# Two conditioned mixture-of-experts layers with token dispatch and shared experts

A Trainium2 kernel in raw Bass, and a series of changes to it. Each change is traced through the code, then its result is given.

The kernel issues its own instruction stream for each engine and orders the streams by counted semaphores. In layer 0, gpsimd scatters token rows into `rows0`. The block loops then load `blk_x`, run the gate, up and down matmuls, and scatter results to `back0`. In layer 1, a skewed loop over `NG` groups of `G` = 4 token tiles adds the residual, applies the conditioning network, and ranks tokens per expert in rounds through `rank1` and `first_slots`. The ranked rows go to `rows1`, and a loop over `NQ` row groups runs the experts with weights split into high and low parts by `split_weights`. `Fori` bodies are written once, so their waits carry run-time counts computed from `it`.

## The inputs

The reference program's inputs, by name, type and shape:

~~~text
x: float32 [128, 32, 128]
itok_B_0_15: int32 [128]
itok_B_0_8: int32 [128]
L0_cond_weights: float32 [16, 128, 128]
L0_cond_b: float32 [16, 128]
L0_ffn_w_router: float32 [16, 128]
L0_ffn_gate_up_proj: float32 [16, 128, 512]
L0_ffn_down_proj: float32 [16, 256, 128]
L0_ffn_w_gate: float32 [256, 128]
L0_ffn_w_up: float32 [256, 128]
L0_ffn_w_down: float32 [128, 256]
L1_cond_W1: float32 [10, 128, 32]
L1_cond_b1: float32 [10, 32]
L1_cond_W2: float32 [10, 32, 128]
L1_cond_b2: float32 [10, 128]
L1_cond_gamma: float32 [10, 128]
L1_cond_beta: float32 [10, 128]
L1_ffn_router_w: float32 [128, 8]
L1_ffn_w1: float32 [8, 128, 512]
L1_ffn_b1: float32 [8, 512]
L1_ffn_w2: float32 [8, 512, 128]
L1_ffn_b2: float32 [8, 128]
L1_ffn_sw1: float32 [128, 512]
L1_ffn_sb1: float32 [512]
L1_ffn_sw2: float32 [512, 128]
L1_ffn_sb2: float32 [128]
~~~

## The kernel

This version passes the check below. Parts that the changes do not touch are left out, as marked.

~~~python
import concourse.bass as bass
from concourse import mybir
from contextlib import ExitStack
def adaln_moe_two_layers(
    nc: bass.Bass,
    x: bass.AP,
    subj: bass.AP,
    lang: bass.AP,
    c0_w: bass.AP,
    c0_b: bass.AP,
    f0_router: bass.AP,
    f0_gate_up: bass.AP,
    f0_down: bass.AP,
    f0_sh_gate: bass.AP,
    f0_sh_up: bass.AP,
    f0_sh_down: bass.AP,
    c1_w1: bass.AP,
    c1_b1: bass.AP,
    c1_w2: bass.AP,
    c1_b2: bass.AP,
    c1_gamma: bass.AP,
    c1_beta: bass.AP,
# ... lines 23 to 32 left out
):
# ... lines 34 to 37 left out
    ALU = mybir.AluOpType
    ACT = mybir.ActivationFunctionType
    AX = mybir.AxisListType
    ds = bass.ds
    P = 128
    T, H = x.shape
    B = subj.shape[1]
    S = T // B
    NSUB = c0_w.shape[0]
# ... lines 47 to 49 left out
    NLANG = c1_b2.shape[0]
    A = c1_w1.shape[1] // NLANG
    E1, _, F1 = f1_w1.shape
    C1 = F1 // P
    TOP_K = 2
    CAP = min(max(4, -(-TOP_K * 5 * T // (4 * E1))), T)
    SHARED_SCALE = 0.1
    LN_EPS = 1e-5
    BIG = 2.0 ** 120
    TINY = 1.1920929e-07
    NT = T // P
    G = 4
    NG = NT // G
    GB = G * P // S
    GP = G * P
    QB = P // S
    NBLK = NT + E0 - 1
    NBLKP = -(-NBLK // 4) * 4
    U = 2
    UP = U * P
    GPE = CAP // UP
    NQ = E1 * GPE
    ROW = H + 1
    FAR = 65536
    DROP = 16384
    HID = NLANG * A
    NCH = -(-HID // P)
    TAIL = HID - (NCH - 1) * P
    LASTK = TAIL + NLANG
    KROWS = [P] * (NCH - 1) + [LASTK]
    assert CAP % UP == 0 and TAIL % 32 == 0 and NG % 2 == 0 and E1 % 2 == 0 and GPE % 2 == 1
    rows0 = nc.dram_tensor("rows0", (NBLKP * P, ROW), fp32).ap()
    back0 = nc.dram_tensor("back0", (T, H), fp32).ap()
    rows1 = nc.dram_tensor("rows1", (E1 * CAP, ROW), fp32).ap()
    back1 = nc.dram_tensor("back1", (TOP_K * T, H), fp32).ap()
# ... lines 85 to 91 left out
    with ctx:
        def sb(name, shape, dt=fp32):
            return ctx.enter_context(nc.sbuf_tensor(name, shape, dt))
        def sem(name):
            return ctx.enter_context(nc.semaphore(name))
# ... lines 97 to 129 left out
        NX = GPE
        GX = 4 * F1
        grp_x = [w_gu[:, GX + k * U * ROW:GX + (k + 1) * U * ROW].rearrange("p (u r) -> p u r", r=ROW)
                 for k in range(NX)]
        FX = GX + NX * U * ROW
        back = [[a[:, o + g * GP:o + (g + 1) * GP].rearrange("p (i h) -> p i h", h=H) for g in range(NG)]
                for a, o in ((w_dn, 0), (w_gu, FX))]
        w1h = [sb(f"w1h{k}", [P, F1], fp32r) for k in range(2)]
        w1l = [sb(f"w1l{k}", [P, F1], fp32r) for k in range(2)]
        b1r = [sb(f"b1r{k}", [P, C1]) for k in range(2)]
        b2r = [sb(f"b2r{k}", [P, H]) for k in range(2)]
        blk_x = [sb(f"blk_x{s}", [P, ROW]) for s in range(4)]
        blk_y = [sb(f"blk_y{s}", [P, H]) for s in range(4)]
        blk_i = [sb(f"blk_i{s}", [P, 1], i32) for s in range(4)]
        blk_xT = [sb(f"blk_xT{k}", [P, P]) for k in range(2)]
        blk_s = [sb(f"blk_s{k}", [P, F0]) for k in range(2)]
        blk_a = [sb(f"blk_a{k}", [P, F0]) for k in range(2)]
        blk_aT = [sb(f"blk_aT{k}", [P, F0]) for k in range(2)]
        grp_y = [sb(f"grp_y{k}", [P, U, H]) for k in range(2)]
        grp_i = [sb(f"grp_i{k}", [P, U], i32) for k in range(NX)]
# ... lines 150 to 167 left out
        RT = NT // 4
        assert RT % G == 0
        W = NT * E0
# ... lines 171 to 204 left out
        PS = [ctx.enter_context(nc.psum_tensor(f"PS{i}", [P, 512], fp32)) for i in range(8)]
# ... lines 206 to 304 left out
        o_st = sem("o_st")
        pool_turn = sem("pool_turn")
        block = ctx.enter_context(nc.Block())
        mm = nc.tensor.matmul
        def at(ap, i):
            return ap[i] if isinstance(i, int) else ap[ds(i, 1)].squeeze(0)
        def tile(buf, i):
            return buf[:, i * P:(i + 1) * P]
        @block.sync
        def _(sp):
            sp.dma_start(acc[:, 0:G, :], x_g[0]).then_inc(x_ld[0], 16)
            sp.dma_start(w0off[:, :], subj).then_inc(ld_small, 16)
            sp.dma_start(subjI[:, :], subj.partition_broadcast(NSUB)).then_inc(ld_tab, 16)
# ... lines 318 to 321 left out
            for g in range(1, NG):
                sp.dma_start(acc[:, g * G:(g + 1) * G, :], x_g[g]).then_inc(x_ld[g], 16)
            sp.dma_start(shg[:, :], f0_sh_gate).then_inc(ld_sh0, 16)
            sp.dma_start(shu[:, :], f0_sh_up).then_inc(ld_sh0, 16)
# ... lines 326 to 353 left out
            sp.dma_start(sb2[:, :], f1_sh_b2.partition_broadcast(P)).then_inc(ld_l1, 16)
            def load_block(j, s, first=False):
                if not first:
                    sp.wait_ge(e_xt, j - 3)
                    sp.wait_ge(e_ix, j - 3)
                sp.dma_start(blk_x[s][:, :], at(rows0_b, j)).then_inc(bx_ld[s], 16)
            sp.wait_ge(sc0, 16 * NT)
            for j in range(4):
# ... lines 362 to 365 left out
            for s in range(4):
                sp.wait_ge(by_st[s], 16 * (NBLKP // 4))
            for g in range(NG):
                if g >= 4:
                    sp.wait_ge(x1_done, g - 3)
                sp.dma_start(y0g[g % 4], back0_g[g]).then_inc(y0_ld[g % 4], 16)
            def load_weights(e, k, split=None):
                if split is not None:
                    sp.wait_ge(w_sp, split)
                sp.dma_start(w1r[k], at(f1_w1, e)).then_inc(w_ld[k], 16)
            def load_rest(e, k, free_at=None):
                if free_at is not None:
                    sp.wait_ge(q_oc, free_at)
                sp.dma_start(w2r[k], at(f1_w2, e).rearrange("(c p) h -> p c h", p=P)).then_inc(wb_ld[k], 16)
                sp.dma_start(b1r[k][:, :], at(f1_b1, e)).then_inc(wb_ld[k], 16)
                sp.dma_start(b2r[k][:, :], f1_b2[ds(e, 1), :].partition_broadcast(P)).then_inc(wb_ld[k], 16)
            def load_group(m, k, first=False):
                if not first:
                    sp.wait_ge(q_xt, m - (NX - 1))
                    sp.wait_ge(q_ix, m - (NX - 1))
                sp.dma_start(grp_x[k], at(rows1_q, m)).then_inc(gx_ld[k], 16)
# ... lines 387 to 392 left out
            for m in range(NX):
                load_group(m, m, first=True)
            with sp.Fori(0, E1 // 2 - 1) as it:
                for u in range(2 * GPE):
                    load_group(it * (2 * GPE) + (NX + u), u % NX)
                    if u == 0:
                        load_weights(it * 2 + 2, 0, it * 4 + 2)
                    if u == GPE:
                        load_rest(it * 2 + 2, 0, it * (2 * GPE) + GPE)
                        load_weights(it * 2 + 3, 1, it * 4 + 4)
                    if u == 2 * GPE - 1:
                        load_rest(it * 2 + 3, 1, it * (2 * GPE) + 2 * GPE)
            for m in range(NX + (E1 // 2 - 1) * 2 * GPE, NQ):
                load_group(m, m % NX)
            for k in range(2):
                sp.wait_ge(gy_st[k], 16 * U * (NQ // 2))
# ... lines 409 to 411 left out
            for g in range(NG):
                sp.wait_ge(f_ac, g + 1)
                sp.dma_start(out_g[g], acc[:, g * G:(g + 1) * G, :]).then_inc(o_st, 16)
            sp.wait_ge(o_st, 16 * NG)
        @block.gpsimd
        def _(pool):
            gp = nc.gpsimd
            gp.memset(ident[:, :], 0.0).then_inc(poolk, 1)
            pool.wait_ge(poolk, 1)
            gp.affine_select(out=ident[:, :], in_=ident[:, :], compare_op=ALU.not_equal, fill=1.0,
                             base=0, pattern=[[-1, P]], channel_multiplier=1).then_inc(poolk, 1)
            gp.memset(zrow[:, :], 0.0).then_inc(poolk, 1)
            gp.memset(tri[:, :], -1.0).then_inc(poolk, 1)
            gp.memset(ones_b[:, :], 1.0).then_inc(poolk, 1)
            gp.memset(rst[:, :], 1.0).then_inc(poolk, 1)
            gp.memset(rst1[:, :], 1.0).then_inc(poolk, 1)
            pool.wait_ge(poolk, 7)
            gp.affine_select(out=tri[:, :], in_=tri[:, :], compare_op=ALU.is_ge, fill=0.0,
                             base=0, pattern=[[-1, P]], channel_multiplier=1).then_inc(poolk, 1)
            gp.memset(rst[:, :].rearrange("p (e i) -> p e i", i=NT)[:, :, 0:1], 0.0).then_inc(poolk, 1)
            gp.memset(rst1[:, :].rearrange("p (e i) -> p e i", i=RT)[:, :, 0:1], 0.0).then_inc(poolk, 1)
            gp.iota(rowI[:, :], pattern=[[1, 1]], base=0, channel_multiplier=1).then_inc(poolk, 1)
            gp.iota(codes[:, :], pattern=[[-P, NT]], base=FAR, channel_multiplier=-1,
                    allow_small_or_imprecise_dtypes=True).then_inc(poolk, 1)
# ... lines 436 to 443 left out
            gp.iota(colL[:, HID:NCH * P], pattern=[[1, NCH * P - HID]], base=0, channel_multiplier=0,
                    allow_small_or_imprecise_dtypes=True).then_inc(poolk, 1)
            gp.memset(ones_f[:, :], 1.0).then_inc(poolk, 1)
            gp.memset(epsc[:, :], LN_EPS).then_inc(poolk, 1)
            pool.wait_ge(poolk, 19)
            gp.tensor_copy(disp[:, :, H:ROW], codes[:, :].unsqueeze(2)).then_inc(codes0, 1)
            pool.wait_ge(zero0, 16 * (NBLKP // 4))
            pool.wait_ge(slots0, 1)
            pool.wait_ge(codes0, 1)
            for t in range(NT):
                if t % G == 0:
                    pool.wait_ge(scaled, t + G)
                gp.indirect_dma_start(rows0, bass.IndirectOffsetOnAxis(ap=slot[:, 0, t:t + 1], axis=0),
                                      disp[:, t, :], None, bounds_check=NBLKP * P - 1,
                                      oob_is_err=False).then_inc(sc0, 16)
            last_token = pool.to_reg(T - 1)
            with pool.Fori(0, NBLKP // 4) as it:
                for s in range(4):
                    pool.wait_ge(e_oc, it * 4 + (s + 1))
                    pool.sem_inc(pool_turn)
                    gp.indirect_dma_start(back0, bass.IndirectOffsetOnAxis(ap=blk_i[s][:, 0:1], axis=0),
                                          blk_y[s][:, :], None, bounds_check=last_token,
                                          oob_is_err=False).then_inc(by_st[s], 16)
            pool.wait_ge(zero1, 16 * (E1 * CAP // (4 * P) + TOP_K * T // (8 * P)))
            HT = NT // 2
            for k in range(TOP_K):
                for t in range(NT):
                    if k == 0 and t % RT == 0:
                        pool.wait_ge(slots1, t // RT + 1)
                        pool.wait_ge(b_tk, (t + RT) // G)
                    if k == 1 and t == 0:
                        pool.wait_ge(slots1, NT // RT + 1)
                    gp.indirect_dma_start(rows1, bass.IndirectOffsetOnAxis(ap=slot[:, k, t:t + 1], axis=0),
                                          disp[:, t, :], None, bounds_check=E1 * CAP - 1,
                                          oob_is_err=False).then_inc(sc1[k][t // HT], 16)
                    if (k, t) in ((0, NT - 8), (1, HT - 8)):
                        h = k
                        pool.wait_ge(sc1[0][h], 16 * HT)
                        half = slice(h * HT, (h + 1) * HT)
                        gp.tensor_scalar(disp[:, half, H:ROW], codes[:, half].unsqueeze(2), float(-T), None,
                                         ALU.add).then_inc(codes1, 1)
                        pool.wait_ge(codes1, h + 1)
            last_row = pool.to_reg(TOP_K * T - 1)
            with pool.Fori(0, E1 // 2) as it:
                for v in range(2 * GPE):
                    k = v % 2
                    pool.wait_ge(q_oc, it * (2 * GPE) + (v + 1))
                    pool.sem_inc(pool_turn)
                    for u in range(U):
                        gp.indirect_dma_start(back1, bass.IndirectOffsetOnAxis(ap=grp_i[v % NX][:, u:u + 1], axis=0),
                                              grp_y[k][:, u, :], None, bounds_check=last_row,
                                              oob_is_err=False).then_inc(gy_st[k], 16)
        @block.scalar
        def _(eng):
            sc = nc.scalar
            def cp(dst, src):
                return sc.activation(dst, src, ACT.Copy)
# ... lines 501 to 503 left out
            def copy_x(n):
                eng.wait_ge(pe_xt, n + 1)
                cp(xT[n % 2][:, :], PS[0][:, :]).then_inc(xT_done, 1)
# ... lines 507 to 534 left out
            def copy_xT(j, k):
                eng.wait_ge(e_xt, j + 1)
                cp(blk_xT[k][:, :], PS[5 + k][:, 0:P]).then_inc(e_xc, 1)
            def silu(j, k):
                eng.wait_ge(e_gu, j + 1)
                sc.activation(blk_s[k][:, :], PS[k][:, 0:F0], ACT.Silu).then_inc(e_sl, 1)
            def copy_aT(j, k):
                eng.wait_ge(e_ta, j + 1)
                cp(blk_aT[k][:, :], PS[2 + k][:, 0:F0]).then_inc(e_at, 1)
            def act_stage(j, k, first=False, last=False):
                if not last:
                    copy_xT(j + 1, 1 - k)
                silu(j, k)
                if not first:
                    copy_aT(j - 1, 1 - k)
# ... lines 550 to 559 left out
            def copy_x1(n):
                eng.wait_ge(b_xt, n + 1)
                cp(xh[n % 2][:, :], PS[0][:, :]).then_inc(b_xc, 1)
            def copy_rows(m):
                eng.wait_ge(b_bt, m + 1)
                cp(disp[:, m * G:(m + 1) * G, 0:H],
                   PS[6][:, :].rearrange("p (i h) -> p i h", h=H)).then_inc(b_tk, 1)
            def shared1_silu(n):
                for c in range(C1):
                    eng.wait_ge(s_gu, C1 * n + c + 1)
                    eng.wait_ge(b_w2, NG)
                    if n >= 2:
                        eng.wait_ge(s_dn, n - 1)
                    sc.activation(act[n % 2][:, c, :], PS[c][:, :], ACT.Silu,
                                  bias=sb1[:, c:c + 1]).then_inc(s_sl, 1)
# ... lines 575 to 604 left out
            def q_copy(q, q_slot):
                eng.wait_ge(q_xt, q + 1)
                cp(xh[q_slot][:, 0:UP], PS[0][:, 0:UP]).then_inc(q_xc, 1)
            def q_silu(q, k, e, biases=None):
                if biases is not None:
                    eng.wait_ge(wb_ld[e], biases)
                for c in range(C1):
                    if c % 2 == 0:
                        eng.wait_ge(q_gu, q * (C1 // 2) + (c // 2 + 1))
                    sc.activation(act[k][:, c, 0:UP], PS[1 + k * (C1 // 2) + c // 2][:, (c % 2) * UP:(c % 2 + 1) * UP],
                                  ACT.Silu, bias=b1r[e][:, c:c + 1]).then_inc(q_sl, 1)
            def q_stage(q, b, it48=0, last=False):
                if not last:
                    q_copy(q + 1, (b + 1) % 2)
                q_silu(q, b % 2, b // GPE % 2,
                       it48 + (b // (2 * GPE) + 1) * 48 if b % GPE == 0 else None)
# ... lines 621 to 634 left out
        def _(dve):
            v = nc.vector
            chain = [0]
            def link(ins):
                chain[0] += 1
                ins.then_inc(dch, 1)
                dve.wait_ge(dch, chain[0])
            def bc(ap, shape):
                return ap.to_broadcast(shape)
            v.memset(a_w1[:, HID:NCH * P], 0.0)
            link(v.memset(w_at[:, :, :], 0))
            v.memset(a_b1[TAIL:LASTK, NCH - 1:NCH], 1.0).then_inc(dve_ready, 1)
            dve.wait_ge(ld_small, 16)
            link(v.tensor_scalar(w0off[:, :], w0off[:, :], float(H), None, ALU.mult))
            dve.wait_ge(poolk, 19)
            link(v.tensor_copy(rowF[:, :], rowI[:, :]))
            link(v.tensor_scalar(other[:, :], colL[:, :], rowF[0:NLANG, :], -BIG, ALU.not_equal, ALU.mult))
# ... lines 652 to 661 left out
            def first_max(vals, ne, keys, out, i0, n):
                shape = [P, n, ne]
                w3 = lambda a: a[:, i0 * ne:(i0 + n) * ne].rearrange("p (i e) -> p i e", e=ne)
                top, best = m1[:, i0:i0 + n], m3[:, i0:i0 + n]
                link(v.tensor_reduce(top, w3(vals), AX.X, ALU.max))
                link(v.tensor_tensor(w3(keys), w3(vals), bc(top.unsqueeze(2), shape), ALU.is_equal))
                link(v.tensor_tensor(w3(keys), w3(keys), bc(revE[:, E0 - ne:E0].unsqueeze(1), shape), ALU.mult))
                link(v.tensor_reduce(best, w3(keys), AX.X, ALU.max))
                link(v.tensor_tensor(out, w3(keys), bc(best.unsqueeze(2), shape), ALU.is_equal))
# ... lines 671 to 673 left out
            for n in range(NG + 1):
                if n >= 1:
                    m = n - 1
                    dve.wait_ge(pe_ht, n)
                    v.tensor_tensor(featT[:, m * GP:n * GP].rearrange("p (b s) -> p b s", s=S),
                                    PS[5][:, :].rearrange("p (b s) -> p b s", s=S),
                                    bc(c0bT[:, m * GB:n * GB].unsqueeze(2), [P, GB, S]),
                                    ALU.add).then_inc(hT_done, 1)
                if n < NG:
                    for b in range(2, 4):
# ... lines 684 to 692 left out
            def glu0(n):
                for c in range(C0):
                    dve.wait_ge(sil_done, C0 * n + c + 1)
                    dve.wait_ge(pe_gu, 2 * C0 * n + 2 * c + 2)
                    if n >= 2:
                        dve.wait_ge(pe_dn, n - 1)
                    v.tensor_tensor(act[n % 2][:, c, :], PS[2 * c + 1][:, :], sil[:, c, :],
                                    ALU.mult).then_inc(act_done, 1)
            def add0(n):
                dve.wait_ge(pe_dn, n + 1)
                a = acc[:, n * G:(n + 1) * G, :]
                v.tensor_tensor(a, a, PS[4][:, :].rearrange("p (i h) -> p i h", h=H), ALU.add).then_inc(acc0, 1)
            v.engine_nop().then_inc(mx0, 1)
            link(v.tensor_tensor_scan(seen[:, :], rst[:, :], mask[:, :], 0.0, ALU.mult, ALU.add))
# ... lines 707 to 723 left out
            v.tensor_scalar(w_at[:, 0:NBLKP, 0], bexp[:, :], float(F0x2), None, ALU.mult)
            v.tensor_scalar(w_at[:, 2:NBLKP + 2, 1], bexp[:, :], float(C0 * H), None, ALU.mult).then_inc(blocks0, 1)
            for n in range(1, NG + 1):
                if n < NG:
                    glu0(n)
                add0(n - 1)
            def index(j, s, turn, first=False):
                dve.wait_ge(bx_ld[s], turn * 16 + 16)
                if not first:
                    dve.wait_ge(by_st[s], turn * 16)
                v.tensor_scalar(blk_i[s][:, :], blk_x[s][:, H:ROW], -1.0, float(FAR), ALU.mult,
                                ALU.add).then_inc(e_ix, 1)
            def glu(j, k):
                dve.wait_ge(e_sl, j + 1)
                v.tensor_tensor(blk_a[k][:, :], PS[k][:, F0:F0x2], blk_s[k][:, :], ALU.mult).then_inc(e_ac, 1)
            def result(j, s):
                dve.wait_ge(e_dn, j + 1)
                v.tensor_copy(blk_y[s][:, :], PS[4 if s % 2 == 0 else 7][:, 0:H]).then_inc(e_oc, 1)
            def dve_stage(j, s, turn, first=False):
                index(j, s, turn, first)
                glu(j, s % 2)
                if not (isinstance(j, int) and j < 2):
                    result(j - 2, (s - 2) % 4)
            for j in range(4):
                dve_stage(j, j, 0, first=True)
            with dve.Fori(0, NBLKP // 4 - 1) as it:
                for s in range(4):
                    dve_stage(it * 4 + (4 + s), s, it + 1)
            for j in range(NBLKP - 2, NBLKP):
                result(j, j % 4)
            dve.wait_ge(acc0, NG)
            def residual(n):
                dve.wait_ge(y0_ld[n % 4], 16 * (n // 4 + 1))
                a = acc[:, n * G:(n + 1) * G, :]
                v.tensor_tensor(a, a, y0g[n % 4], ALU.add).then_inc(x1_done, 1)
            WE = NT * E1
            L3 = [P, NT, E1]
            def choice_slots(k, i0, n, pos):
                cols = slice(k * WE + i0 * E1, k * WE + (i0 + n) * E1)
                link(v.scalar_tensor_tensor(out=keep[:, cols], in0=pos, scalar=float(CAP), in1=mask[:, cols],
                                            op0=ALU.is_lt, op1=ALU.mult))
                link(v.tensor_tensor(et(t3[:, cols], n), et(pos, n), bc(baseE[:, :].unsqueeze(2), [P, E1, n]),
                                     ALU.add))
                if k == 0:
                    v.engine_nop().then_inc(b_rk, 1)
                link(v.tensor_tensor(t3[:, cols], t3[:, cols], keep[:, cols], ALU.mult))
                link(v.tensor_reduce(slotF[:, k, i0:i0 + n], by_t(t3[:, cols], n), AX.X, ALU.add))
                v.tensor_scalar(slot[:, k, i0:i0 + n], slotF[:, k, i0:i0 + n], float(DROP), None,
                                ALU.add).then_inc(slots1, 1)
            def first_choices(r):
                cols = slice(r * RT * E1, (r + 1) * RT * E1)
                first_max(lg, E1, t2, by_t(mask[:, cols], RT), r * RT, RT)
                link(v.tensor_tensor_scan(seen[:, cols], rst1[:, :], mask[:, cols], 0.0, ALU.mult, ALU.add))
                v.engine_nop().then_inc(mk1, 1)
            def first_slots(r):
                dve.wait_ge(pe_rank1, r + 1)
                last = et(seen[:, r * RT * E1:(r + 1) * RT * E1], RT)[:, :, RT - 1]
                if r == 0:
                    link(v.tensor_copy(before[:, :], last))
                else:
                    link(v.tensor_tensor(before[:, :], before[:, :], last, ALU.add))
                choice_slots(0, r * RT, RT, PS[7][:, WE:WE + RT * E1])
            def x1_low(n):
                dve.wait_ge(b_xc, n + 1)
                if n >= 2:
                    dve.wait_ge(b_w1, NCH * (n - 1))
                v.tensor_tensor(xl[n % 2][:, :], PS[0][:, :], xh[n % 2][:, :].bitcast(fp32),
                                ALU.subtract).then_inc(b_xl, 1)
            dve.wait_ge(ld_l1, 16 * (2 * (NCH - 1) + 8))
            link(v.tensor_copy(a_w1h[:, :], a_w1[:, :]))
            v.tensor_tensor(a_w1l[:, :], a_w1[:, :], a_w1h[:, :].bitcast(fp32), ALU.subtract).then_inc(b_ws, 1)
            residual(0)
            x1_low(0)
            residual(1)
            for n in range(NG + 3):
                if n + 1 < NG:
                    x1_low(n + 1)
                if n + 2 < NG:
                    residual(n + 2)
                if (n - 3) * G % RT == 0 and n > 3:
                    first_slots((n - 3) * G // RT - 1)
                if 1 <= n < NG + 1:
                    m = n - 1
                    k = m % 2
                    dve.wait_ge(b_w2, n)
                    dve.wait_ge(x1_done, n)
                    if m >= 2:
                        dve.wait_ge(b_nt, m - 1)
# ... lines 812 to 819 left out
                if 2 <= n < NG + 2:
                    g = n - 2
                    dve.wait_ge(b_nt, g + 1)
                    f3 = featT[:, g * GP:(g + 1) * GP].rearrange("p (b s) -> p b s", s=S)
                    link(v.tensor_tensor(f3, PS[5][:, :].rearrange("p (b s) -> p b s", s=S),
                                         bc(gamT[:, g * GB:(g + 1) * GB].unsqueeze(2), [P, GB, S]), ALU.mult))
                    v.tensor_tensor(f3, f3, bc(betT[:, g * GB:(g + 1) * GB].unsqueeze(2), [P, GB, S]),
                                    ALU.add).then_inc(b_xn, 1)
                if 1 <= n < NG + 1:
                    dve.wait_ge(b_std, n)
                    link(v.reciprocal(rstd[k][:, :], rstd[k][:, :]))
                    v.scalar_tensor_tensor(out=nmr[k][:, :], in0=mv[:, :, 0], scalar=-1.0, in1=rstd[k][:, :],
                                           op0=ALU.mult, op1=ALU.mult).then_inc(b_nb, 1)
                if n >= 3:
                    m = n - 3
# ... lines 835 to 839 left out
            def add1(n):
                dve.wait_ge(s_dn, n + 1)
                a = acc[:, n * G:(n + 1) * G, :]
                link(v.scalar_tensor_tensor(out=a, in0=PS[4][:, :].rearrange("p (i h) -> p i h", h=H),
                                            scalar=SHARED_SCALE, in1=a, op0=ALU.mult, op1=ALU.add))
                v.tensor_tensor(a, a, bc(sb2[:, :].unsqueeze(1), [P, G, H]), ALU.add).then_inc(s_ac, 1)
            link(v.tensor_reduce(m1[:, :], te(lg[:, 0:WE], E1), AX.X, ALU.max))
            v.tensor_tensor(te(t1[:, 0:WE], E1), te(lg[:, 0:WE], E1), bc(m1[:, :].unsqueeze(2), L3),
# ... lines 848 to 876 left out
            for n in range(3, NG):
                add1(n)
            def q_index(k, turn):
                dve.wait_ge(gx_ld[k], turn * 16 + 16)
                v.tensor_scalar(grp_i[k][:, :], grp_x[k][:, :, H], -1.0, float(FAR), ALU.mult,
                                ALU.add).then_inc(q_ix, 1)
            def q_low(q, k):
                dve.wait_ge(q_xc, q + 1)
                v.tensor_tensor(xl[k][:, 0:UP], PS[0][:, 0:UP], xh[k][:, 0:UP].bitcast(fp32),
                                ALU.subtract).then_inc(q_xl, 1)
            def split_weights(k, loaded, e2):
                dve.wait_ge(w_ld[k], loaded)
                v.tensor_copy(w1h[k][:, :], w1r[k]).then_inc(w_sp, 1)
                dve.wait_ge(w_sp, e2 + 1)
                v.tensor_tensor(w1l[k][:, :], w1r[k], w1h[k][:, :].bitcast(fp32), ALU.subtract).then_inc(w_sp, 1)
            def q_result(q, k, e, turn=None):
                dve.wait_ge(q_dn, q + 1)
                if turn is not None:
                    dve.wait_ge(gy_st[k], turn * (16 * U))
                v.tensor_tensor(grp_y[k][:, :, :], PS[5 + k][:, 0:UP].rearrange("p (u h) -> p u h", h=H),
                                bc(b2r[e][:, :].unsqueeze(1), [P, U, H]), ALU.add).then_inc(q_oc, 1)
            def q_stage(q, b, it2=0, itg=0, it4=0, it16=0):
                if not (isinstance(q, int) and q + 2 >= NQ):
                    q_index((b + 2) % NX, it2 + (b + 2) // NX)
                    q_low(q + 2, b % 2)
                q_result(q, b % 2, b // GPE % 2, itg + b // 2 if b >= 2 else None)
                if b % (2 * GPE) == 1:
                    split_weights(1, it16 + 16 * (b // (2 * GPE) + 1), it4 + (b // (2 * GPE) * 4 + 2))
                if b % (2 * GPE) == GPE + 1 and not (isinstance(q, int) and q + GPE >= NQ):
                    split_weights(0, it16 + 16 * (b // (2 * GPE) + 2), it4 + (b // (2 * GPE) * 4 + 4))
            split_weights(0, 16, 0)
            q_index(0, 0)
            q_index(1, 0)
            q_low(0, 0)
            q_low(1, 1)
            for q in range(2):
                q_stage(q, q)
            with dve.Fori(0, E1 // 2 - 1) as it:
                for u in range(2 * GPE):
                    q_stage(it * (2 * GPE) + (2 + u), 2 + u, it * 2, it * GPE, it * 4, it * 16)
            for q in range(2 + (E1 // 2 - 1) * 2 * GPE, NQ):
                q_stage(q, q)
            for g in range(NG):
                dve.wait_ge(fy_ld[g], 16 * TOP_K)
                for i in range(G):
                    t = g * G + i
# ... lines 923 to 926 left out
                a = acc[:, g * G:(g + 1) * G, :]
                v.tensor_tensor(a, a, back[1][g], ALU.add).then_inc(f_ac, 1)
        @block.tensor
        def _(pe):
            def tr(dst, src, k=P):
                return nc.tensor.transpose(dst, src, ident[0:k, 0:k])
            def x_in(n):
                pe.wait_ge(x_ld[n], 16)
                if n >= 1:
                    pe.wait_ge(xT_done, n)
                for i in range(G):
                    last = tr(tile(PS[0], i), acc[:, n * G + i, :])
                last.then_inc(pe_xt, 1)
# ... lines 940 to 987 left out
            def shared0_up(n):
                for c in range(C0):
                    for w, b in ((shg, 2 * c), (shu, 2 * c + 1)):
                        if n >= 1:
                            pe.wait_ge(act_done, C0 * (n - 1) + c + 1)
                        mm(PS[b][:, :], w[:, c * P:(c + 1) * P], featT[:, n * GP:(n + 1) * GP],
                           start=True, stop=True).then_inc(pe_gu, 1)
            def shared0_down(n):
                pe.wait_ge(act_done, C0 * (n + 1))
                if n >= 1:
                    pe.wait_ge(acc0, n)
                for i in range(G):
                    for c in range(C0):
                        last = mm(tile(PS[4], i), tile(act[n % 2][:, c, :], i), shd[:, c, :],
                                  start=c == 0, stop=c == C0 - 1)
                last.then_inc(pe_dn, 1)
# ... lines 1004 to 1008 left out
            mm(PS[5][:, :], tri[:, :], mask[:, :], start=True, stop=False)
            mm(PS[5][:, :], ones_b[:, :], seen[:, :], start=False, stop=True).then_inc(pe_rank0, 1)
            for n in range(1, NG):
                shared0_up(n)
                shared0_down(n - 1)
            shared0_down(NG - 1)
            def x_tr(j, s, turn, k):
                pe.wait_ge(bx_ld[s], turn * 16 + 16)
                tr(PS[5 + k][:, 0:P], blk_x[s][:, 0:H]).then_inc(e_xt, 1)
            def gate_up(j, k, off):
                pe.wait_ge(e_xc, j + 1)
                mm(PS[k][:, :], blk_xT[k][:, :], w_gu[:, ds(off, F0x2)], start=True, stop=True).then_inc(e_gu, 1)
            def a_tr(j, k):
                pe.wait_ge(e_ac, j + 1)
                for c in range(C0):
                    last = tr(tile(PS[2 + k], c), tile(blk_a[k], c))
                last.then_inc(e_ta, 1)
            def down(j, k, off, first=False):
                pe.wait_ge(e_at, j + 1)
                if not first:
                    pe.wait_ge(e_oc, j - 1)
                for c in range(C0):
                    last = mm(PS[4 if k == 0 else 7][:, 0:H], blk_aT[k][:, c * P:(c + 1) * P],
                              w_dn[:, ds(off + c * H, H)], start=c == 0, stop=c == C0 - 1)
                last.then_inc(e_dn, 1)
            def offsets(j, n):
                _, vals = nc.values_load_multi_w_load_instructions(
                    w_at[0:1, ds(j, n), :].rearrange("o j k -> o (j k)"), engines=(mybir.EngineType.PE,), min_val=0,
                    max_val=(E0 - 1) * max(F0x2, C0 * H),
                    skip_runtime_bounds_check_because="a count of at most E0 - 1, times the stride")
                return vals[0::2], [nc.s_assert_within(
                    v, 0, (E0 - 1) * C0 * H, skip_runtime_bounds_check_because="the down weights' stride")
                    for v in vals[1::2]]
            pe.wait_ge(acc0, NG)
            pe.wait_ge(blocks0, 1)
            pe.wait_ge(slots0, 1)
            pe.wait_ge(tok_done, NG)
            pe.wait_ge(ld_gu, 16)
            pe.wait_ge(ld_dn, 16)
            def pe_stages(j0, turn, offs_g, offs_d):
                for i in range(len(offs_g)):
                    j = j0 + i
                    static = isinstance(j, int)
                    if not (static and j == NBLKP - 1):
                        x_tr(j + 1, (i + 1) % 4, turn + (i + 1) // 4, (i + 1) % 2)
                    gate_up(j, i % 2, offs_g[i])
                    if not (static and j < 2):
                        down(j - 2, i % 2, offs_d[i], first=static and j < 4)
                    if not (static and j < 1):
                        a_tr(j - 1, (i + 1) % 2)
# ... lines 1059 to 1066 left out
            down(NBLKP - 1, 1, od[1])
            pe.wait_ge(e_oc, NBLKP)
            pe.wait_ge(ld_l1, 16 * (2 * (NCH - 1) + 8))
            def x1_in(n):
                pe.wait_ge(x1_done, n + 1)
                if n >= 1:
                    pe.wait_ge(b_xl, n)
                for i in range(G):
                    last = tr(tile(PS[0], i), acc[:, n * G + i, :])
                last.then_inc(b_xt, 1)
            WE = NT * E1
            def rank1(r):
                cols = slice(r * RT * E1, (r + 1) * RT * E1)
                pos = PS[7][:, WE:WE + RT * E1]
                pe.wait_ge(mk1, r + 1)
                pe.wait_ge(b_lc, (r + 1) * RT // G)
                mm(pos, tri[:, :], mask[:, cols], start=True, stop=False)
                last = mm(pos, ones_b[:, :], seen[:, cols], start=False, stop=r == 0)
                if r:
                    last = mm(pos.rearrange("p (e i) -> p e i", i=RT), ones_b[:, :],
                              before[:, :].unsqueeze(2).to_broadcast([P, E1, RT]), start=False, stop=True)
                last.then_inc(pe_rank1, 1)
            def shared1_up(n):
                for c in range(C1):
                    if n >= 1:
                        pe.wait_ge(s_sl, C1 * (n - 1) + c + 1)
                    mm(PS[c][:, :], sw1[:, c * P:(c + 1) * P], featT[:, n * GP:(n + 1) * GP],
                       start=True, stop=True).then_inc(s_gu, 1)
            pe.wait_ge(b_ws, 1)
            x1_in(0)
            for n in range(NG + 3):
# ... lines 1098 to 1104 left out
                if n < NG:
# ... lines 1106 to 1108 left out
                    for c in range(NCH):
                        cols = slice(c * P, (c + 1) * P)
                        mm(PS[1 + c][:, :], a_w1h[:, cols], xh[n % 2][:, :], start=True, stop=False)
                        mm(PS[1 + c][:, :], a_w1h[:, cols], xl[n % 2][:, :], start=False, stop=False)
                        mm(PS[1 + c][:, :], a_w1l[:, cols], xh[n % 2][:, :], start=False, stop=False)
                        mm(PS[1 + c][:, :].rearrange("p (b s) -> p b s", s=S), other[:, cols],
                           hot1b[:, n * GB:(n + 1) * GB].unsqueeze(2).to_broadcast([NLANG, GB, S]),
                           start=False, stop=True).then_inc(b_w1, 1)
                if (n - 3) * G % RT == 0 and n > 3:
                    rank1((n - 3) * G // RT - 1)
                if 1 <= n < NG + 1:
                    m = n - 1
                    pe.wait_ge(b_rl, NCH * n)
                    if m >= 1:
                        pe.wait_ge(b_var, m)
                    for i in range(G):
                        for c in range(NCH):
                            last = mm(tile(PS[4], i), tile(act[m % 2][0:KROWS[c], c, :], i),
                                      a_w2[0:KROWS[c], c, :], start=c == 0, stop=c == NCH - 1)
                    last.then_inc(b_w2, 1)
                if 2 <= n < NG + 2:
                    m = n - 2
                    pe.wait_ge(b_nm, m + 1)
                    if m >= 1:
                        pe.wait_ge(b_xn, m)
                    for i in range(G):
                        last = tr(tile(PS[5], i), nrm[m % 2][:, i, :])
# ... lines 1136 to 1151 left out
            def shared1_down(n):
                pe.wait_ge(s_sl, C1 * (n + 1))
                if n >= 1:
                    pe.wait_ge(s_ac, n)
                for i in range(G):
                    for c in range(C1):
                        last = mm(tile(PS[4], i), tile(act[n % 2][:, c, :], i), sw2[:, c, :],
                                  start=c == 0, stop=c == C1 - 1)
                last.then_inc(s_dn, 1)
# ... lines 1161 to 1167 left out
            mm(PS[5][:, 0:WE], tri[:, :], mask[:, WE:2 * WE], start=True, stop=False)
            mm(PS[5][:, 0:WE], ones_b[:, :], seen[:, WE:2 * WE], start=False, stop=True).then_inc(pe_rank1, 1)
            shared1_down(1)
            for n in range(3, NG):
                shared1_up(n)
                shared1_down(n - 1)
            shared1_down(NG - 1)
            def q_tr(k, turn):
                pe.wait_ge(gx_ld[k], turn * 16 + 16)
                for u in range(U):
                    last = tr(tile(PS[0], u), grp_x[k][:, u, 0:H])
                last.then_inc(q_xt, 1)
            def q_up(q, k, e):
                for c in range(C1):
                    y = PS[1 + k * (C1 // 2) + c // 2][:, (c % 2) * UP:(c % 2 + 1) * UP]
                    high, low = (w[e][:, c * P:(c + 1) * P] for w in (w1h, w1l))
                    mm(y, high, xh[k][:, 0:UP], start=True, stop=False)
                    mm(y, high, xl[k][:, 0:UP], start=False, stop=False)
                    last = mm(y, low, xh[k][:, 0:UP], start=False, stop=True)
                    if c % 2 == 1:
                        last.then_inc(q_gu, 1)
            def q_down(q, k, e, first=False):
                pe.wait_ge(q_sl, q * C1 + C1)
                if not first:
                    pe.wait_ge(q_oc, q - 1)
                for u in range(U):
                    for c in range(C1):
                        last = mm(PS[5 + k][:, u * P:(u + 1) * P], act[k][:, c, u * P:(u + 1) * P],
                                  w2r[e][:, c, :], start=c == 0, stop=c == C1 - 1)
                last.then_inc(q_dn, 1)
            def q_stage(q, w, e, we, k, turn, weights=None, first=False, last=False):
                pe.wait_ge(q_xl, q + 1)
                if not last:
                    q_tr(k, turn)
                if weights is not None:
                    pe.wait_ge(w_sp, weights)
                q_up(q, w, e)
                if not (isinstance(q, int) and q == 0):
                    q_down(q - 1, 1 - w, we, first=first)
            def q_args(b, it2=0, it4=0):
                return (b % 2, b // GPE % 2, (b - 1) // GPE % 2, (b + 1) % NX, it2 + (b + 1) // NX,
                        it4 + 2 * (b // GPE + 1) if b % GPE == 0 else None)
            pe.wait_ge(s_ac, NG)
            q_tr(0, 0)
            for q in range(3):
                q_stage(q, *q_args(q), first=True)
            with pe.Fori(0, E1 // 2 - 1) as it:
                for u in range(2 * GPE):
                    q_stage(it * (2 * GPE) + (3 + u), *q_args(3 + u, it * 2, it * 4))
            for q in range(3 + (E1 // 2 - 1) * 2 * GPE, NQ):
                q_stage(q, *q_args(q), last=q == NQ - 1)
            q_down(NQ - 1, (NQ - 1) % 2, (E1 - 1) % 2)
def kernel(**inputs):
    import numpy as np
    import concourse.bacc as bacc
# ... lines 1223 to 1260 left out
    args = [nc.dram_tensor(f"in_{k}", a.shape, mybir.dt.from_np(a.dtype), kind="ExternalInput").ap()
            for k, a in arrays.items()]
    res = nc.dram_tensor("out_x", (nb * ns, h), mybir.dt.float32, kind="ExternalOutput").ap()
# ... lines 1264 to 1267 left out
~~~

## The check

Each version is built for the chip and then run in the instruction-level simulator with its race detector on. The run must end, and the outputs must be finite and agree with the reference within bounds. A version can fail by a data race (a PSUM bank conflict among them), a semaphore race, a deadlock, NaN or inf, wrong values, a read of memory that it has not written, or a refusal by the build. The simulator fills memory that was never written with NaN and refuses most reads of bytes that still belong to an earlier tile.

## Change 1, to the kernel above

~~~diff
--- before.py
+++ after.py
@@ -140,7 +140,7 @@
         b2r = [sb(f"b2r{k}", [P, H]) for k in range(2)]
         blk_x = [sb(f"blk_x{s}", [P, ROW]) for s in range(4)]
         blk_y = [sb(f"blk_y{s}", [P, H]) for s in range(4)]
-        blk_i = [sb(f"blk_i{s}", [P, 1], i32) for s in range(4)]
+        blk_i = [sb(f"blk_i{s}", [P, 1], i32) for s in range(8)]
         blk_xT = [sb(f"blk_xT{k}", [P, P]) for k in range(2)]
         blk_s = [sb(f"blk_s{k}", [P, F0]) for k in range(2)]
         blk_a = [sb(f"blk_a{k}", [P, F0]) for k in range(2)]
@@ -308,6 +308,10 @@
         mm = nc.tensor.matmul
         def at(ap, i):
             return ap[i] if isinstance(i, int) else ap[ds(i, 1)].squeeze(0)
+        def residual(ops, eng, n):
+            eng.wait_ge(y0_ld[n % 4], 16 * (n // 4 + 1))
+            a = acc[:, n * G:(n + 1) * G, :]
+            ops.tensor_tensor(a, a, y0g[n % 4], ALU.add).then_inc(x1_done, 1)
         def tile(buf, i):
             return buf[:, i * P:(i + 1) * P]
         @block.sync
@@ -1114,18 +1118,20 @@
                         mm(PS[1 + c][:, :].rearrange("p (b s) -> p b s", s=S), other[:, cols],
                            hot1b[:, n * GB:(n + 1) * GB].unsqueeze(2).to_broadcast([NLANG, GB, S]),
                            start=False, stop=True).then_inc(b_w1, 1)
-                if (n - 3) * G % RT == 0 and n > 3:
-                    rank1((n - 3) * G // RT - 1)
                 if 1 <= n < NG + 1:
                     m = n - 1
                     pe.wait_ge(b_rl, NCH * n)
                     if m >= 1:
                         pe.wait_ge(b_var, m)
                     for i in range(G):
+                        if i == 2 and (n - 3) * G % RT == 0 and n > 3:
+                            rank1((n - 3) * G // RT - 1)
                         for c in range(NCH):
                             last = mm(tile(PS[4], i), tile(act[m % 2][0:KROWS[c], c, :], i),
                                       a_w2[0:KROWS[c], c, :], start=c == 0, stop=c == NCH - 1)
                     last.then_inc(b_w2, 1)
+                elif (n - 3) * G % RT == 0 and n > 3:
+                    rank1((n - 3) * G // RT - 1)
                 if 2 <= n < NG + 2:
                     m = n - 2
                     pe.wait_ge(b_nm, m + 1)
~~~

The change moves `rank1` on the tensor engine between the second and third tiles of the `PS[4]` group, raises `blk_i` to eight buffers, and defines a block-level `residual(ops, eng, n)`. Two things are to be checked: whether `rank1`, now behind the `b_rl` and `b_var` waits, still reaches `pe_rank1` without a wait cycle with `first_slots`, and whether the vector block's `residual(n)` calls resolve to its own definition.

`first_slots(r)` waits for `pe_rank1` at `r + 1` in vector iteration n, ahead of `dve.wait_ge(b_w2, n)`. Of the waits now ahead of `rank1`, `b_rl` at `NCH * n` covers hidden products through group n - 1, issued on the tensor engine in iteration n - 1. `b_var` at `m` = n - 1 covers `PS[4]` groups through n - 2. Vector iteration n - 1 already multiplies `mv` and `rstd` of group n - 2 after `b_std`. Neither count needs work behind `first_slots`, so no circle forms.

`i == 2` occurs once in four tiles, and the `elif` serves rounds whose n is past `NG`, so each round raises `pe_rank1` once. Tiles 0 and 1 have ended their accumulation, and `rank1` writes `PS[7]`. The Trainium skill, page "PSUM — Partial Sum Buffer", limits a first matmul's clearing to its own bank.

The vector function keeps its local `def residual(n)`, which shadows the block-level name, and its calls pass one argument. Layer 0 indexes `blk_i[s]` with s from 0 to 3 only.

Verdict: it passes the check.

Result: the version passed the check.

## Change 2, to the kernel above

~~~diff
--- before.py
+++ after.py
@@ -642,7 +642,6 @@
             def bc(ap, shape):
                 return ap.to_broadcast(shape)
             v.memset(a_w1[:, HID:NCH * P], 0.0)
-            link(v.memset(w_at[:, :, :], 0))
             v.memset(a_b1[TAIL:LASTK, NCH - 1:NCH], 1.0).then_inc(dve_ready, 1)
             dve.wait_ge(ld_small, 16)
             link(v.tensor_scalar(w0off[:, :], w0off[:, :], float(H), None, ALU.mult))
~~~

The change removes the linked `memset` that zeroes `w_at` at the start of the vector block. Two things are to be checked: whether every element of `w_at` that `offsets` loads is written by the two `tensor_scalar` calls before `blocks0`, and whether the `a_w1` `memset` is still ordered before its later users by `dve_ready` and the remaining `link` calls.

The two calls write `w_at[:, 0:NBLKP, 0]` and `w_at[:, 2:NBLKP + 2, 1]`. Column 1 is shifted by two rows because `pe_stages` runs `down(j - 2, ...)` beside `gate_up(j, ...)`. That leaves column 1 of rows 0 and 1, and column 0 of rows `NBLKP` and `NBLKP + 1`, covered by neither call.

`offsets(j, n)` loads `w_at[0:1, ds(j, n), :]`, both columns of each row, and separates them afterwards with `vals[0::2]` and `vals[1::2]`. The gate offset of block 0 is row 0, column 0, so the load that fetches it also reads row 0, column 1. `pe.wait_ge(blocks0, 1)` puts the load behind both calls, but neither wrote that word. `pe_stages` skips `down` for j below 2, so this value addresses nothing and a chip would not be harmed by it; the check's rule on unwritten memory is broken.

The `a_w1` `memset` does not decide: several vector instructions and `link` waits separate it from its reader `link(v.tensor_copy(a_w1h[:, :], a_w1[:, :]))` on the same engine.

Verdict: it reads memory that it has not written, or goes out of bounds.

Result: the version read memory that it had not written, or went out of bounds.

~~~text
RuntimeError: Attempt to read data for sbuf tensor w_at (id: 118) accessed memory that's partially uninitialized
~~~

## Change 3, to the kernel above

~~~diff
--- before.py
+++ after.py
@@ -913,7 +913,7 @@
                 q_stage(q, q)
             with dve.Fori(0, E1 // 2 - 1) as it:
                 for u in range(2 * GPE):
-                    q_stage(it * (2 * GPE) + (2 + u), 2 + u, it * 2, it * GPE, it * 4, it * 16)
+                    q_stage(it * (2 * GPE) + (2 + u), 2 + u, it, it * 2, it * GPE)
             for q in range(2 + (E1 // 2 - 1) * 2 * GPE, NQ):
                 q_stage(q, q)
             for g in range(NG):
~~~

The change passes `it, it * 2, it * GPE` in place of four loop-dependent arguments to the vector block's `q_stage` inside its `Fori`. Two things are to be checked: whether the three values land on the parameters of `q_stage` that need them, and whether the resulting waits on `gx_ld`, `gy_st`, `w_ld` and `w_sp` name the right counts in every iteration.

After `b`, `q_stage` declares `it2=0, itg=0, it4=0, it16=0`. The three positional values bind `it2` to `it`, `itg` to `it * 2` and `it4` to `it * GPE`, while `it16` stays 0. Every one of the four is off once `it` is 1.

Take `it` = 1, u = 0, so b = 2. `q_index` reads slot `4 % NX` for group `2 * GPE + 4`. With `NX = GPE`, that is the slot's fill number 2 + 4 // NX, counted from 0, and its load brings `gx_ld` to 16 * (3 + 4 // NX). The turn passed is 1 + 4 // NX, so the wait names 16 fewer, a count that the previous fill already met in trip 0. The sync engine's load into those `w_gu` columns can still be writing while the `tensor_scalar` reads them.

`gy_st` and `w_sp` also get wrong counts, since `GPE` is odd and equals neither 2 nor 4, and `w_ld` loses 16 per trip. `q_result` follows `q_index` within the stage, and `split_weights` first runs in a trip at b = `GPE + 1`, so the `grp_x` read comes first.

Verdict: it fails with a data race.

Result: the version failed with a data race.

~~~text
RaceCondition: Single-core race (core 0)
READ(w_gu) without proper synchronization with prior op WRITE(w_gu) that updates gx_ld4 to 48, but this READ only waited on gx_ld4 >= 32. The prior op is SDMA packets on HWDGE queue of SP (qSPDynamicHW) engines 0,1,2,3,4,5,6,7,8,9,10,11,12,13,14,15 (#156 on engine 0).
Prior Instruction I-356 :  SP DMACopy out=[dt.float32@w_gu_set+3080:[[8192, 128], [129, 2], [1, 129]], R64[SP_bcreg0_lo:SP_bcreg0_hi]] in=[dt.float32@rows1_set:R[SP_tmp_354][[129, 128], [16512, 2], [1, 129]], R64[SP_bcreg0_lo:SP_bcreg0_hi]] queue=qSPDynamicHW mode=Copy oob_is_err=True cce_op=AluOpType.bypass single_packet=False ant_dge_precooked=True  update:S[gx_ld4]+=16
[cut]
~~~

## Change 4, to the kernel above

~~~diff
--- before.py
+++ after.py
@@ -396,10 +396,10 @@
                 for u in range(2 * GPE):
                     load_group(it * (2 * GPE) + (NX + u), u % NX)
                     if u == 0:
-                        load_weights(it * 2 + 2, 0, it * 4 + 2)
+                        load_weights(it * 2 + 2, 0, it * 2 + 1)
                     if u == GPE:
                         load_rest(it * 2 + 2, 0, it * (2 * GPE) + GPE)
-                        load_weights(it * 2 + 3, 1, it * 4 + 4)
+                        load_weights(it * 2 + 3, 1, it * 2 + 2)
                     if u == 2 * GPE - 1:
                         load_rest(it * 2 + 3, 1, it * (2 * GPE) + 2 * GPE)
             for m in range(NX + (E1 // 2 - 1) * 2 * GPE, NQ):
@@ -884,10 +884,9 @@
                 dve.wait_ge(q_xc, q + 1)
                 v.tensor_tensor(xl[k][:, 0:UP], PS[0][:, 0:UP], xh[k][:, 0:UP].bitcast(fp32),
                                 ALU.subtract).then_inc(q_xl, 1)
-            def split_weights(k, loaded, e2):
+            def split_weights(k, loaded):
                 dve.wait_ge(w_ld[k], loaded)
-                v.tensor_copy(w1h[k][:, :], w1r[k]).then_inc(w_sp, 1)
-                dve.wait_ge(w_sp, e2 + 1)
+                link(v.tensor_copy(w1h[k][:, :], w1r[k]))
                 v.tensor_tensor(w1l[k][:, :], w1r[k], w1h[k][:, :].bitcast(fp32), ALU.subtract).then_inc(w_sp, 1)
             def q_result(q, k, e, turn=None):
                 dve.wait_ge(q_dn, q + 1)
@@ -895,16 +894,16 @@
                     dve.wait_ge(gy_st[k], turn * (16 * U))
                 v.tensor_tensor(grp_y[k][:, :, :], PS[5 + k][:, 0:UP].rearrange("p (u h) -> p u h", h=H),
                                 bc(b2r[e][:, :].unsqueeze(1), [P, U, H]), ALU.add).then_inc(q_oc, 1)
-            def q_stage(q, b, it2=0, itg=0, it4=0, it16=0):
+            def q_stage(q, b, it1=0, it2=0, itg=0):
                 if not (isinstance(q, int) and q + 2 >= NQ):
                     q_index((b + 2) % NX, it2 + (b + 2) // NX)
                     q_low(q + 2, b % 2)
                 q_result(q, b % 2, b // GPE % 2, itg + b // 2 if b >= 2 else None)
                 if b % (2 * GPE) == 1:
-                    split_weights(1, it16 + 16 * (b // (2 * GPE) + 1), it4 + (b // (2 * GPE) * 4 + 2))
+                    split_weights(1, 16 * (it1 + b // (2 * GPE) + 1))
                 if b % (2 * GPE) == GPE + 1 and not (isinstance(q, int) and q + GPE >= NQ):
-                    split_weights(0, it16 + 16 * (b // (2 * GPE) + 2), it4 + (b // (2 * GPE) * 4 + 4))
-            split_weights(0, 16, 0)
+                    split_weights(0, 16 * (it1 + b // (2 * GPE) + 2))
+            split_weights(0, 16)
             q_index(0, 0)
             q_index(1, 0)
             q_low(0, 0)
@@ -913,7 +912,7 @@
                 q_stage(q, q)
             with dve.Fori(0, E1 // 2 - 1) as it:
                 for u in range(2 * GPE):
-                    q_stage(it * (2 * GPE) + (2 + u), 2 + u, it * 2, it * GPE, it * 4, it * 16)
+                    q_stage(it * (2 * GPE) + (2 + u), 2 + u, it, it * 2, it * GPE)
             for q in range(2 + (E1 // 2 - 1) * 2 * GPE, NQ):
                 q_stage(q, q)
             for g in range(NG):
@@ -1204,16 +1203,16 @@
                 q_up(q, w, e)
                 if not (isinstance(q, int) and q == 0):
                     q_down(q - 1, 1 - w, we, first=first)
-            def q_args(b, it2=0, it4=0):
+            def q_args(b, it2=0):
                 return (b % 2, b // GPE % 2, (b - 1) // GPE % 2, (b + 1) % NX, it2 + (b + 1) // NX,
-                        it4 + 2 * (b // GPE + 1) if b % GPE == 0 else None)
+                        it2 + (b // GPE + 1) if b % GPE == 0 else None)
             pe.wait_ge(s_ac, NG)
             q_tr(0, 0)
             for q in range(3):
                 q_stage(q, *q_args(q), first=True)
             with pe.Fori(0, E1 // 2 - 1) as it:
                 for u in range(2 * GPE):
-                    q_stage(it * (2 * GPE) + (3 + u), *q_args(3 + u, it * 2, it * 4))
+                    q_stage(it * (2 * GPE) + (3 + u), *q_args(3 + u, it * 2))
             for q in range(3 + (E1 // 2 - 1) * 2 * GPE, NQ):
                 q_stage(q, *q_args(q), last=q == NQ - 1)
             q_down(NQ - 1, (NQ - 1) % 2, (E1 - 1) % 2)
~~~

The change makes `split_weights` raise `w_sp` once per expert, orders its copy before its subtraction through `link`, and rescales the counts that depend on `w_sp`. Two things are to be checked: whether the `dch` wait in `link` holds the subtraction behind the `w1h` copy in every iteration of the `Fori`, and whether the `w_sp` thresholds in `load_weights` and `q_args` match one increment per split.

`link` adds one to the Python number `chain[0]` when its line is written and places that number in `dve.wait_ge(dch, chain[0])`. The `Fori` body is written once, so its numbers stay fixed while `dch` goes on rising. Let `dch` be c before the loop. The body splits slot 0 at b = `GPE + 1`, waiting for c + 1, and slot 1 at b = `2 * GPE + 1`, waiting for c + 2. Trip 0 leaves `dch` at c + 2.

In trip 1 the wait for c + 1 is already met before the copy into `w1h[0]` finishes. The subtraction reads `w1h[0]` as the very next vector operation, with no effective wait. The Trainium skill, page "VectorE: DVE Perf Modes", says the drain between vector operations does not make such a read safe, so `w1l[0]` can be built from stale data.

The `w_sp` counts agree. Expert e's split raises it to e + 1; `load_weights` names `it * 2 + 1` and `it * 2 + 2`, and `q_args` names `it2 + (b // GPE + 1)`. The unheld read of `w1h[0]` remains.

Verdict: it fails with a data race.

Result: the version failed with a data race.

~~~text
RaceCondition: Single-core race (core 0)
READ(w1h0) without proper synchronization with prior op WRITE(w1h0) which is DVE instruction #545, but this READ is only synchronized with DVE instructions through #540.
Prior Instruction I-2552 : DVE TensorCopy wait:S[w_ld0]>=R[DVE_tmp_2549] out=[dt.float32r@w1h0_set:[[512, 128], [1, 512]]] in=[dt.float32@w_gu_set:[[8192, 128], [1, 512]]]  update:S[dch]++1
Current Instruction I-2554 : DVE TensorTensor wait:S[dch]>=155 out=[dt.float32r@w1l0_set:[[512, 128], [1, 512]]] in=[dt.float32@w_gu_set:[[8192, 128], [1, 512]], dt.float32@w1h0_set:[[512, 128], [1, 512]]] op=AluOpType.subtract  update:S[w_sp]++1
~~~

## Change 5, to the kernel above

This one passes the check and is taken as given; a later change starts from it.

~~~diff
--- before.py
+++ after.py
@@ -140,7 +140,7 @@
         b2r = [sb(f"b2r{k}", [P, H]) for k in range(2)]
         blk_x = [sb(f"blk_x{s}", [P, ROW]) for s in range(4)]
         blk_y = [sb(f"blk_y{s}", [P, H]) for s in range(4)]
-        blk_i = [sb(f"blk_i{s}", [P, 1], i32) for s in range(4)]
+        blk_i = [sb(f"blk_i{s}", [P, 1], i32) for s in range(8)]
         blk_xT = [sb(f"blk_xT{k}", [P, P]) for k in range(2)]
         blk_s = [sb(f"blk_s{k}", [P, F0]) for k in range(2)]
         blk_a = [sb(f"blk_a{k}", [P, F0]) for k in range(2)]
@@ -457,11 +457,12 @@
                                       disp[:, t, :], None, bounds_check=NBLKP * P - 1,
                                       oob_is_err=False).then_inc(sc0, 16)
             last_token = pool.to_reg(T - 1)
-            with pool.Fori(0, NBLKP // 4) as it:
-                for s in range(4):
-                    pool.wait_ge(e_oc, it * 4 + (s + 1))
+            with pool.Fori(0, NBLKP // 8) as it:
+                for c in range(8):
+                    s = c % 4
+                    pool.wait_ge(e_oc, it * 8 + (c + 1))
                     pool.sem_inc(pool_turn)
-                    gp.indirect_dma_start(back0, bass.IndirectOffsetOnAxis(ap=blk_i[s][:, 0:1], axis=0),
+                    gp.indirect_dma_start(back0, bass.IndirectOffsetOnAxis(ap=blk_i[c][:, 0:1], axis=0),
                                           blk_y[s][:, :], None, bounds_check=last_token,
                                           oob_is_err=False).then_inc(by_st[s], 16)
             pool.wait_ge(zero1, 16 * (E1 * CAP // (4 * P) + TOP_K * T // (8 * P)))
@@ -727,30 +728,30 @@
                 if n < NG:
                     glu0(n)
                 add0(n - 1)
-            def index(j, s, turn, first=False):
-                dve.wait_ge(bx_ld[s], turn * 16 + 16)
-                if not first:
-                    dve.wait_ge(by_st[s], turn * 16)
-                v.tensor_scalar(blk_i[s][:, :], blk_x[s][:, H:ROW], -1.0, float(FAR), ALU.mult,
+            def index(c, turn):
+                dve.wait_ge(bx_ld[c % 4], turn * 32 + (c // 4 + 1) * 16)
+                v.tensor_scalar(blk_i[c][:, :], blk_x[c % 4][:, H:ROW], -1.0, float(FAR), ALU.mult,
                                 ALU.add).then_inc(e_ix, 1)
             def glu(j, k):
                 dve.wait_ge(e_sl, j + 1)
                 v.tensor_tensor(blk_a[k][:, :], PS[k][:, F0:F0x2], blk_s[k][:, :], ALU.mult).then_inc(e_ac, 1)
-            def result(j, s):
+            def result(j, s, stored=None):
                 dve.wait_ge(e_dn, j + 1)
+                if stored is not None:
+                    dve.wait_ge(by_st[s], stored)
                 v.tensor_copy(blk_y[s][:, :], PS[4 if s % 2 == 0 else 7][:, 0:H]).then_inc(e_oc, 1)
-            def dve_stage(j, s, turn, first=False):
-                index(j, s, turn, first)
-                glu(j, s % 2)
+            def dve_stage(j, c, turn=0, stored=None):
+                index(c, turn)
+                glu(j, c % 2)
                 if not (isinstance(j, int) and j < 2):
-                    result(j - 2, (s - 2) % 4)
-            for j in range(4):
-                dve_stage(j, j, 0, first=True)
-            with dve.Fori(0, NBLKP // 4 - 1) as it:
-                for s in range(4):
-                    dve_stage(it * 4 + (4 + s), s, it + 1)
+                    result(j - 2, (c - 2) % 4, stored)
+            for j in range(8):
+                dve_stage(j, j, stored=16 if j >= 6 else None)
+            with dve.Fori(0, NBLKP // 8 - 1) as it:
+                for c in range(8):
+                    dve_stage(it * 8 + (8 + c), c, it + 1, it * 32 + 16 * ((c + 2) // 4 + 1))
             for j in range(NBLKP - 2, NBLKP):
-                result(j, j % 4)
+                result(j, j % 4, 16 * (j // 4))
             dve.wait_ge(acc0, NG)
             def residual(n):
                 dve.wait_ge(y0_ld[n % 4], 16 * (n // 4 + 1))
@@ -800,8 +801,6 @@
                     x1_low(n + 1)
                 if n + 2 < NG:
                     residual(n + 2)
-                if (n - 3) * G % RT == 0 and n > 3:
-                    first_slots((n - 3) * G // RT - 1)
                 if 1 <= n < NG + 1:
                     m = n - 1
                     k = m % 2
@@ -825,6 +824,8 @@
                                          bc(gamT[:, g * GB:(g + 1) * GB].unsqueeze(2), [P, GB, S]), ALU.mult))
                     v.tensor_tensor(f3, f3, bc(betT[:, g * GB:(g + 1) * GB].unsqueeze(2), [P, GB, S]),
                                     ALU.add).then_inc(b_xn, 1)
+                if (n - 3) * G % RT == 0 and n > 3:
+                    first_slots((n - 3) * G // RT - 1)
                 if 1 <= n < NG + 1:
                     dve.wait_ge(b_std, n)
                     link(v.reciprocal(rstd[k][:, :], rstd[k][:, :]))
@@ -1114,8 +1115,6 @@
                         mm(PS[1 + c][:, :].rearrange("p (b s) -> p b s", s=S), other[:, cols],
                            hot1b[:, n * GB:(n + 1) * GB].unsqueeze(2).to_broadcast([NLANG, GB, S]),
                            start=False, stop=True).then_inc(b_w1, 1)
-                if (n - 3) * G % RT == 0 and n > 3:
-                    rank1((n - 3) * G // RT - 1)
                 if 1 <= n < NG + 1:
                     m = n - 1
                     pe.wait_ge(b_rl, NCH * n)
@@ -1126,6 +1125,8 @@
                             last = mm(tile(PS[4], i), tile(act[m % 2][0:KROWS[c], c, :], i),
                                       a_w2[0:KROWS[c], c, :], start=c == 0, stop=c == NCH - 1)
                     last.then_inc(b_w2, 1)
+                if (n - 3) * G % RT == 0 and n > 3:
+                    rank1((n - 3) * G // RT - 1)
                 if 2 <= n < NG + 2:
                     m = n - 2
                     pe.wait_ge(b_nm, m + 1)
~~~

## Change 6, on top of change 5

~~~diff
--- before.py
+++ after.py
@@ -308,6 +308,10 @@
         mm = nc.tensor.matmul
         def at(ap, i):
             return ap[i] if isinstance(i, int) else ap[ds(i, 1)].squeeze(0)
+        def residual(ops, eng, n):
+            eng.wait_ge(y0_ld[n % 4], 16 * (n // 4 + 1))
+            a = acc[:, n * G:(n + 1) * G, :]
+            ops.tensor_tensor(a, a, y0g[n % 4], ALU.add).then_inc(x1_done, 1)
         def tile(buf, i):
             return buf[:, i * P:(i + 1) * P]
         @block.sync
@@ -465,6 +469,10 @@
                     gp.indirect_dma_start(back0, bass.IndirectOffsetOnAxis(ap=blk_i[c][:, 0:1], axis=0),
                                           blk_y[s][:, :], None, bounds_check=last_token,
                                           oob_is_err=False).then_inc(by_st[s], 16)
+            pool.wait_ge(acc0, NG)
+            pool.wait_ge(x1_done, 2)
+            for n in range(2, NG):
+                residual(gp, pool, n)
             pool.wait_ge(zero1, 16 * (E1 * CAP // (4 * P) + TOP_K * T // (8 * P)))
             HT = NT // 2
             for k in range(TOP_K):
@@ -753,10 +761,6 @@
             for j in range(NBLKP - 2, NBLKP):
                 result(j, j % 4, 16 * (j // 4))
             dve.wait_ge(acc0, NG)
-            def residual(n):
-                dve.wait_ge(y0_ld[n % 4], 16 * (n // 4 + 1))
-                a = acc[:, n * G:(n + 1) * G, :]
-                v.tensor_tensor(a, a, y0g[n % 4], ALU.add).then_inc(x1_done, 1)
             WE = NT * E1
             L3 = [P, NT, E1]
             def choice_slots(k, i0, n, pos):
@@ -793,14 +797,14 @@
             dve.wait_ge(ld_l1, 16 * (2 * (NCH - 1) + 8))
             link(v.tensor_copy(a_w1h[:, :], a_w1[:, :]))
             v.tensor_tensor(a_w1l[:, :], a_w1[:, :], a_w1h[:, :].bitcast(fp32), ALU.subtract).then_inc(b_ws, 1)
-            residual(0)
+            for n in range(2):
+                residual(v, dve, n)
             x1_low(0)
-            residual(1)
             for n in range(NG + 3):
                 if n + 1 < NG:
                     x1_low(n + 1)
-                if n + 2 < NG:
-                    residual(n + 2)
+                if (n - 3) * G % RT == 0 and n > 3:
+                    first_slots((n - 3) * G // RT - 1)
                 if 1 <= n < NG + 1:
                     m = n - 1
                     k = m % 2
@@ -824,8 +828,6 @@
                                          bc(gamT[:, g * GB:(g + 1) * GB].unsqueeze(2), [P, GB, S]), ALU.mult))
                     v.tensor_tensor(f3, f3, bc(betT[:, g * GB:(g + 1) * GB].unsqueeze(2), [P, GB, S]),
                                     ALU.add).then_inc(b_xn, 1)
-                if (n - 3) * G % RT == 0 and n > 3:
-                    first_slots((n - 3) * G // RT - 1)
                 if 1 <= n < NG + 1:
                     dve.wait_ge(b_std, n)
                     link(v.reciprocal(rstd[k][:, :], rstd[k][:, :]))
@@ -1121,11 +1123,13 @@
                     if m >= 1:
                         pe.wait_ge(b_var, m)
                     for i in range(G):
+                        if i == 2 and (n - 3) * G % RT == 0 and n > 3:
+                            rank1((n - 3) * G // RT - 1)
                         for c in range(NCH):
                             last = mm(tile(PS[4], i), tile(act[m % 2][0:KROWS[c], c, :], i),
                                       a_w2[0:KROWS[c], c, :], start=c == 0, stop=c == NCH - 1)
                     last.then_inc(b_w2, 1)
-                if (n - 3) * G % RT == 0 and n > 3:
+                elif (n - 3) * G % RT == 0 and n > 3:
                     rank1((n - 3) * G // RT - 1)
                 if 2 <= n < NG + 2:
                     m = n - 2
~~~

The change runs `residual` for groups from 2 on in the gpsimd block, moves `first_slots` earlier, and places `rank1` inside the `PS[4]` tile loop. Two things are to be checked: whether `x1_done`, raised by two engines, reaches each count only after the matching `acc` group is written, and whether `rank1` can raise `pe_rank1` without needing anything the vector block produces after `first_slots`.

The gpsimd block waits for `acc0` at `NG`, so every `add0` has finished, and then for `x1_done` at 2, which the vector calls for groups 0 and 1 raise. From there group n raises the count to n + 1. The Trainium skill, page "GPSIMD Engine Reference", has an instruction complete only when all eight cores are done, and each core takes instructions in turn, so the counts rise in group order. `x1_in(n)` waits for n + 1, and the sync engine refills `y0g[g % 4]` only at `g - 3`. The `by_st` counts that the `y0g` loads need come from scatters issued earlier on gpsimd, so nothing circles.

`rank1(r)` needs `mk1` from `first_choices(r)`, whose `seen` columns `first_slots(r)` reads, so it precedes that call. `b_lc` covers the logits which the same `first_choices` ranks. `b_var` at n - 1 covers group n - 2, whose `mv` and `rstd` vector iteration n - 1 already consumed, and `b_rl` covers group n - 1, multiplied in tensor iteration n - 1. None needs vector work behind `first_slots(r)`, and `i == 2` or the `elif` issues each round of the loop once.

Verdict: it passes the check.

Result: the version passed the check.

## Change 7, on top of change 6

~~~diff
--- before.py
+++ after.py
@@ -761,6 +761,10 @@
             for j in range(NBLKP - 2, NBLKP):
                 result(j, j % 4, 16 * (j // 4))
             dve.wait_ge(acc0, NG)
+            def residual(n):
+                dve.wait_ge(y0_ld[n % 4], 16 * (n // 4 + 1))
+                a = acc[:, n * G:(n + 1) * G, :]
+                v.tensor_tensor(a, a, y0g[n % 4], ALU.add).then_inc(x1_done, 1)
             WE = NT * E1
             L3 = [P, NT, E1]
             def choice_slots(k, i0, n, pos):
@@ -797,9 +801,9 @@
             dve.wait_ge(ld_l1, 16 * (2 * (NCH - 1) + 8))
             link(v.tensor_copy(a_w1h[:, :], a_w1[:, :]))
             v.tensor_tensor(a_w1l[:, :], a_w1[:, :], a_w1h[:, :].bitcast(fp32), ALU.subtract).then_inc(b_ws, 1)
-            for n in range(2):
-                residual(v, dve, n)
+            residual(0)
             x1_low(0)
+            residual(1)
             for n in range(NG + 3):
                 if n + 1 < NG:
                     x1_low(n + 1)
~~~

The change restores a local `residual(n)` in the vector block and places `x1_low(0)` between `residual(0)` and `residual(1)`. Two things are to be checked: whether `x1_low(0)` can complete on `x1_done` at 1 while the gpsimd block waits for 2, and whether `residual` resolves in the vector and gpsimd blocks to the definition whose parameters each call matches.

`x1_low(0)` waits for `b_xc` at 1, raised by `copy_x1(0)` after `b_xt` at 1. `x1_in(0)` raises `b_xt` after `x1_done` at 1 and, with n = 0, skips the `b_xl` wait. The tensor block reaches it after `b_ws`, which the vector block raises before `residual(0)`. That call needs only `y0_ld[0]` at 16, and the sync engine loads the first four groups without an `x1_done` wait. The chain therefore closes on one increment.

`residual(1)` then makes `x1_done` 2, which releases gpsimd. The scatters that the `y0g` loads depend on were issued before gpsimd's wait. `x1_in(1)` overwrites `PS[0]` only after `x1_done` at 2 and `b_xl` at 1, so `x1_low(0)` has finished reading that bank.

The vector function binds `residual` locally by `def residual(n)` before its two one-argument calls. The gpsimd call `residual(gp, pool, n)` passes three arguments to the block-level `residual(ops, eng, n)`. Groups 0 and 1 run on vector and 2 through `NG - 1` on gpsimd, giving `NG` increments, one per group.

Verdict: it passes the check.

Result: the version passed the check.
